# Cross-attention expert and FFN kernel: finer first normalisation groups, quarter-wise first products, a later gate, and a rebalanced FFN tail

A Trainium2 kernel in raw Bass, reviewed for correctness before it was run.

## The reference

~~~python
import numpy as np
import jax
import jax.numpy as jnp
def _softmax(x, axis=-1):
    return jax.nn.softmax(x, axis=axis)
def _gelu(x):
    return jax.nn.gelu(x, approximate=True)
def _silu(x):
    return jax.nn.silu(x)
def _sigmoid(x):
    return jax.nn.sigmoid(x)
def _layernorm(x, axis=-1, eps=1e-05):
    m = jnp.mean(x, axis=axis, keepdims=True)
    v = jnp.var(x, axis=axis, keepdims=True)
    return (x - m) / jnp.sqrt(v + eps)
def _scatter_add(tgt, idx, src, axis=0):
    return tgt.at[idx].add(src)
def _segment_sum(src, seg, n):
    return jax.ops.segment_sum(src, seg, n)
kernel_name = 'mk_xattn_ffn_d1_seqx_r8_947bfa'
def setup_inputs(seed: int=0):
    np.random.seed(seed)
    _w = jnp.asarray
    def _rec_inputs():
        import jax
        import jax.numpy as jnp
        _rk = jax.random.key(seed)
        x = -0.0005207 + 1.001 * jax.random.normal(jax.random.fold_in(_rk, 1), (16, 64, 128), jnp.float32)
        _lenS = 64 - jax.random.randint(jax.random.fold_in(_rk, 7), (16,), 0, max(1, 64 // 4) + 1, jnp.int32)
        _lenS2 = 64 - jax.random.randint(jax.random.fold_in(_rk, 8), (16,), 0, max(1, 64 // 4) + 1, jnp.int32)
        _ctx_512P = jax.random.normal(jax.random.fold_in(_rk, 11), (16, 16, 64), jnp.float32)
        _ctx_512c = jax.random.dirichlet(jax.random.fold_in(_rk, 511), 0.3 * jnp.ones((16,), jnp.float32), (16, 64))
        _ctx_512t = jnp.einsum('bsk,bkd->bsd', _ctx_512c, _ctx_512P)
        _ctx_512t = _ctx_512t * jax.lax.rsqrt(jnp.mean(jnp.square(_ctx_512t)) + 1e-12) * 0.953939
        ctx_512 = 0.502058 + 0.29099 * (_ctx_512t + 0.3 * jax.random.normal(jax.random.fold_in(_rk, 611), (16, 64, 64), jnp.float32))
        itok_BxS2xS_0_7 = jax.random.randint(jax.random.fold_in(_rk, 12), (16, 64, 64), 0, 8, jnp.int32)
        return (x, ctx_512, itok_BxS2xS_0_7)
    x, ctx_512, itok_BxS2xS_0_7 = _rec_inputs()
    def _L0_xattn_setup():
        import jax, jax.numpy as jnp
        import numpy as np
        key = jax.random.key(seed)
        k1, k2, k3, k4, k5 = jax.random.split(key, 5)
        B, K, S, E, I, D = (4, 2, 64, 8, 128, 256)
        x = jax.random.normal(k1, (B, S, I), dtype=jnp.float32)
        weights = jax.random.uniform(k2, (B, K, S), dtype=jnp.float32)
        ensembles = jax.random.randint(k3, (B, K, S), 0, E, dtype=jnp.int64)
        lim1 = float(np.sqrt(6.0 / (D + I)))
        proj_in = jax.random.uniform(k4, (E, D, I), dtype=jnp.float32, minval=-lim1, maxval=lim1)
        proj_out = jax.random.uniform(k5, (E, I, D), dtype=jnp.float32, minval=-lim1, maxval=lim1)
        return {'x': x, 'weights': weights, 'ensembles': ensembles, 'proj_in': proj_in, 'proj_out': proj_out}
    _L0_xattn_all = _L0_xattn_setup()
    _L0_xattn_in = {k: v for k, v in _L0_xattn_all.items() if k in ('proj_in', 'proj_out')}
    del _L0_xattn_all
    def _L0_ffn_setup():
        import jax, jax.numpy as jnp
        import numpy as np
        DIM = 128
        HIDDEN = 384
        SCALE = 1.0 / 127.0
        def _dequant(w_int, dtype):
            return w_int.astype(dtype) * jnp.asarray(SCALE, dtype)
        key = jax.random.key(seed)
        k_x, k_g, k_u, k_d = jax.random.split(key, 4)
        x = jax.random.normal(k_x, (4, 256, DIM), dtype=jnp.float32)
        w_gate = jax.random.randint(k_g, (HIDDEN, DIM), -127, 128, dtype=jnp.int32)
        w_up = jax.random.randint(k_u, (HIDDEN, DIM), -127, 128, dtype=jnp.int32)
        w_down = jax.random.randint(k_d, (DIM, HIDDEN), -127, 128, dtype=jnp.int32)
        return {'x': x, 'w_gate': w_gate, 'w_up': w_up, 'w_down': w_down}
    _L0_ffn_all = _L0_ffn_setup()
    _L0_ffn_in = {k: v for k, v in _L0_ffn_all.items() if k in ('w_gate', 'w_up', 'w_down')}
    del _L0_ffn_all
    return {'x': x, 'ctx_512': ctx_512, 'itok_BxS2xS_0_7': itok_BxS2xS_0_7, 'L0_xattn_proj_in': _L0_xattn_in['proj_in'], 'L0_xattn_proj_out': _L0_xattn_in['proj_out'], 'L0_ffn_w_gate': _L0_ffn_in['w_gate'], 'L0_ffn_w_up': _L0_ffn_in['w_up'], 'L0_ffn_w_down': _L0_ffn_in['w_down']}
def reference(x, ctx_512, itok_BxS2xS_0_7, L0_xattn_proj_in, L0_xattn_proj_out, L0_ffn_w_gate, L0_ffn_w_up, L0_ffn_w_down):
    import jax
    import jax.numpy as jnp
    def _L0_xattn_ref(x, weights, ensembles, proj_in, proj_out):
        import jax, jax.numpy as jnp
        import numpy as np
        E = proj_in.shape[0]
        h = jax.nn.relu(jnp.einsum('edi,bsi->bsed', proj_in, x))
        o = jnp.einsum('eid,bsed->bsei', proj_out, h)
        onehot = jax.nn.one_hot(ensembles, E, dtype=x.dtype)
        gate = jnp.einsum('bks,bkse->bse', weights, onehot)
        return jnp.einsum('bsei,bse->bsi', o, gate)
    def _L0_ffn_ref(x, w_gate, w_up, w_down):
        import jax, jax.numpy as jnp
        import numpy as np
        DIM = 128
        HIDDEN = 384
        SCALE = 1.0 / 127.0
        def _dequant(w_int, dtype):
            return w_int.astype(dtype) * jnp.asarray(SCALE, dtype)
        wg = _dequant(w_gate, x.dtype)
        wu = _dequant(w_up, x.dtype)
        wd = _dequant(w_down, x.dtype)
        gate = jnp.einsum('bsd,hd->bsh', x, wg)
        up = jnp.einsum('bsd,hd->bsh', x, wu)
        h = jax.nn.silu(gate) * up
        return jnp.einsum('bsh,dh->bsd', h, wd)
    x = x + _L0_xattn_ref(_layernorm(x, axis=-1), ctx_512, itok_BxS2xS_0_7, L0_xattn_proj_in, L0_xattn_proj_out)
    x = x + _L0_ffn_ref(_layernorm(x, axis=-1), L0_ffn_w_gate, L0_ffn_w_up, L0_ffn_w_down)
    return x
_drawn_inputs = setup_inputs
def setup_inputs(seed=0):
    import zlib
    import numpy as np
    out = dict(_drawn_inputs(seed))
    spreads = {}
    factors = {}
    for name, (base, spread) in spreads.items():
        noise = np.random.default_rng([zlib.crc32(name.encode()), seed]).standard_normal(out[name].shape)
        drawn = base * np.exp(spread * noise) if base else spread * noise
        out[name] = jnp.asarray(drawn.astype(out[name].dtype))
    for name, factor in factors.items():
        out[name] = (out[name] * factor).astype(out[name].dtype)
    return out
~~~

## The kernel before

This version passed the check below.

~~~python
import concourse.bass as bass
from concourse import mybir
from contextlib import ExitStack
def xattn_ffn_program(
    nc: bass.Bass,
    x_tok: bass.AP,
    x_feat: bass.AP,
    ctx_kt: bass.AP,
    ids_kt: bass.AP,
    w_experts: bass.AP,
    w_ffn: bass.AP,
    out_feat: bass.AP,
):
    f32 = mybir.dt.float32
    f32r = mybir.dt.float32r
    i32 = mybir.dt.int32
    ALU = mybir.AluOpType
    ACT = mybir.ActivationFunctionType
    P = 128
    E = w_experts.shape[1]
    T = x_feat.shape[1]
    N = 512
    Q = N // 2
    HALVES = T // N
    TILES = T // P
    TPH = N // P
    STEPS = HALVES * E
    CH = w_experts.shape[2] // 2 // P
    M = STEPS * CH
    HR = 4
    LAG = 2
    MR = 3
    FC = w_ffn.shape[1] // 3 // P
    QUARTERS = T // Q
    K = QUARTERS * FC
    BY_POOL = K // 2
    GROUPS = [range(0, TPH), range(TPH, TILES), range(TILES, TILES + TPH),
              range(TILES + TPH, TILES + TPH + 2), range(TILES + TPH + 2, 2 * TILES)]
    BY_DVE = [2, 0, 0, 2, 0]
    WARM = 12
    EPS = 1e-5
    SCALE = 1.0 / 127.0
    with ExitStack() as ctx:
        def sb(name, shape, dt=f32):
            return ctx.enter_context(nc.sbuf_tensor(name, shape, dt))
        def bank(name):
            return ctx.enter_context(nc.psum_tensor(name, [P, N], f32))
        def sem(name):
            return ctx.enter_context(nc.semaphore(name))
        xt = sb("xt", [P, TILES, P])
        acc = sb("acc", [P, T])
        cw = sb("cw", [P, T])
        ids = sb("ids", [P, T], i32)
        we = sb("we", [P, E, 2 * CH * P])
        wf = sb("wf", [P, 3 * FC * P], i32)
        ident = sb("ident", [P, P])
        ones = sb("ones", [P, P], f32r)
        zero = sb("zero", [P, N], f32r)
        neg_half = sb("neg_half", [P, TPH])
        table = sb("table", [P, 1])
        stats = sb("stats", [P, 2 * TILES, 6])
        mv = sb("mv", [P, 2 * TILES, 2])
        veps = sb("veps", [P, 2 * TILES])
        rstd = sb("rstd", [P, 2 * TILES])
        shift = sb("shift", [P, 2 * TILES])
        xn = sb("xn", [P, 2 * TILES, P])
        nh = sb("nh", [P, 2 * T], f32r)
        nl = sb("nl", [P, 2 * T], f32r)
        weh = sb("weh", [P, E, 2 * CH * P], f32r)
        wel = sb("wel", [P, E, 2 * CH * P], f32r)
        wff = sb("wff", [P, 3 * FC * P])
        wfh = sb("wfh", [P, 3 * FC * P], f32r)
        wfl = sb("wfl", [P, 3 * FC * P], f32r)
        chl = sb("chl", [P, T], f32r)
        msk = sb("msk", [P, MR, N], f32r)
        gbc = sb("gbc", [P, 2, N])
        gated = sb("gated", [P, 2, N])
        hh = sb("hh", [P, HR, N], f32r)
        hl = sb("hl", [P, HR, N], f32r)
        sg = sb("sg", [P, HR, Q])
        prod = sb("prod", [P, HR, Q])
        fh = sb("fh", [P, K, Q], f32r)
        fl = sb("fl", [P, K, Q], f32r)
        res = sb("res", [P, T])
        hid = [bank(f"hid{i}") for i in range(HR)]
        outp = [bank(f"outp{i}") for i in range(2)]
        gate_ps = bank("gate_ps")
        tr_ps = bank("tr_ps")
        x0_in = [sem(f"x0_in{i}") for i in range(2)]
        x1_in = sem("x1_in")
        cw_in = [sem(f"cw_in{h}") for h in range(HALVES)]
        ids_in = [sem(f"ids_in{h}") for h in range(HALVES)]
        we_in = [sem(f"we_in{e}") for e in range(E)]
        wf_in = sem("wf_in")
        acc_in = sem("acc_in")
        zero_ready = sem("zero_ready")
        zeroed = sem("zeroed")
        ones_ready = sem("ones_ready")
        ident_ready = sem("ident_ready")
        stats_ready = sem("stats_ready")
        aggr_ready = sem("aggr_ready")
        veps_ready = sem("veps_ready")
        rstd_ready = sem("rstd_ready")
        shift_ready = sem("shift_ready")
        y_turned = sem("y_turned")
        n_turned = sem("n_turned")
        norm_ready = sem("norm_ready")
        norm_act_ready = sem("norm_act_ready")
        nh_ready = sem("nh_ready")
        nl_ready = sem("nl_ready")
        w_float = sem("w_float")
        w_hi = sem("w_hi")
        w_lo = sem("w_lo")
        chi_ready = sem("chi_ready")
        chl_ready = sem("chl_ready")
        mask_ready = sem("mask_ready")
        gate_done = sem("gate_done")
        gbc_ready = sem("gbc_ready")
        hid_done = sem("hid_done")
        hh_ready = sem("hh_ready")
        hl_ready = sem("hl_ready")
        out_done = sem("out_done")
        gated_ready = sem("gated_ready")
        acc_done = sem("acc_done")
        acc_last = sem("acc_last")
        up_done = sem("up_done")
        sg_ready = sem("sg_ready")
        prod_ready = sem("prod_ready")
        fh_ready = sem("fh_ready")
        fl_pool_ready = sem("fl_pool_ready")
        fl_ready = sem("fl_ready")
        down_done = sem("down_done")
        res_ready = sem("res_ready")
        stored = sem("stored")
        block = ctx.enter_context(nc.Block())
        def half(t, h):
            return t[:, h * N:(h + 1) * N]
        def quarter(t, q):
            return t[:, q * Q:(q + 1) * Q]
        def group_cols(g):
            return slice(GROUPS[g].start * P, GROUPS[g].stop * P)
        def group_bank(g):
            return gate_ps if g == len(GROUPS) - 1 else tr_ps
        def turned_tile(g, i):
            b = i - GROUPS[g].start
            return group_bank(g)[:, b * P:(b + 1) * P]
        def ffn_block(b):
            return slice(b * FC * P, (b + 1) * FC * P)
        @block.sync
        def _(sp):
            def load_routing(h):
                sp.dma_start(half(cw, h), half(ctx_kt, h)).then_inc(cw_in[h], 16)
                sp.dma_start(half(ids, h), half(ids_kt, h)).then_inc(ids_in[h], 16)
            def load_expert(e):
                sp.dma_start(we[:, e, :], w_experts[:, e, :]).then_inc(we_in[e], 16)
            for i in range(2):
                sp.dma_start(xt[:, 2 * i:2 * i + 2, :], x_tok[:, 2 * i:2 * i + 2, :]).then_inc(x0_in[i], 16)
            load_expert(0)
            load_routing(0)
            load_expert(1)
            sp.dma_start(xt[:, TPH:TILES, :], x_tok[:, TPH:TILES, :]).then_inc(x1_in, 16)
            load_expert(2)
            sp.dma_start(acc[:, :], x_feat).then_inc(acc_in, 16)
            for e in range(3, E):
                load_expert(e)
            load_routing(1)
            sp.dma_start(wf[:, :], w_ffn).then_inc(wf_in, 16)
            for q in range(QUARTERS):
                sp.wait_ge(res_ready, q + 1)
                sp.dma_start(quarter(out_feat, q), quarter(res, q)).then_inc(stored, 16)
            sp.wait_ge(stored, 16 * QUARTERS)
        @block.gpsimd
        def _(pool):
            def lo_expert(e):
                pool.wait_ge(w_hi, e + 1)
                nc.gpsimd.tensor_tensor(wel[:, e, :], we[:, e, :], weh[:, e, :].bitcast(f32),
                                        ALU.subtract).then_inc(w_lo, 1)
            def lo_ffn(b):
                pool.wait_ge(w_float, b + 1)
                pool.wait_ge(w_hi, E + b + 1)
                c = ffn_block(b)
                nc.gpsimd.tensor_tensor(wfl[:, c], wff[:, c], wfh[:, c].bitcast(f32),
                                        ALU.subtract).then_inc(w_lo, 1)
            def reciprocal_root(g):
                pool.wait_ge(veps_ready, g + 1)
                r = slice(GROUPS[g].start, GROUPS[g].stop)
                nc.gpsimd.tensor_tensor(rstd[:, r], veps[:, r], neg_half[:, 0:len(GROUPS[g])],
                                        ALU.pow).then_inc(rstd_ready, 1)
            def accumulate(n, c=slice(0, N)):
                if n == 0:
                    pool.wait_ge(acc_in, 16)
                else:
                    pool.wait_ge(acc_done, n)
                pool.wait_ge(gated_ready, n + 1)
                a = half(acc, n // E)[:, c]
                nc.gpsimd.tensor_tensor(a, a, gated[:, n % 2, c], ALU.add).then_inc(acc_done, 1)
            def lo_prod(k):
                pool.wait_ge(fh_ready, k + 1)
                nc.gpsimd.tensor_tensor(fl[:, k, :], prod[:, k % HR, :], fh[:, k, :].bitcast(f32),
                                        ALU.subtract).then_inc(fl_pool_ready, 1)
            nc.gpsimd.memset(zero[:, :].bitcast(f32), 0.0).then_inc(zero_ready, 1)
            nc.gpsimd.memset(ident[:, :], 0.0).then_inc(zeroed, 1)
            nc.gpsimd.memset(neg_half[:, :], -0.5).then_inc(zeroed, 1)
            nc.gpsimd.memset(ones[:, :].bitcast(f32), 1.0).then_inc(ones_ready, 1)
            pool.wait_ge(zeroed, 2)
            nc.gpsimd.affine_select(out=ident[:, :], in_=ident[:, :], compare_op=ALU.not_equal, fill=1.0,
                                    base=0, pattern=[[-1, P]], channel_multiplier=1).then_inc(ident_ready, 1)
            reciprocal_root(0)
            for e in range(3):
                lo_expert(e)
            for n in range(STEPS - 1):
                if n + 3 < E:
                    lo_expert(n + 3)
                if E + 3 <= n < E + 6:
                    lo_ffn(n - E - 3)
                if n == 0:
                    reciprocal_root(1)
                accumulate(n, slice(0, N) if n < STEPS - 2 else slice(Q, N))
                if n == E:
                    reciprocal_root(2)
            reciprocal_root(3)
            lo_prod(0)
            reciprocal_root(4)
            for k in range(1, BY_POOL):
                lo_prod(k)
        @block.scalar
        def _(act):
            def hi_expert(e):
                act.wait_ge(we_in[e], 16)
                nc.scalar.activation(weh[:, e, :], we[:, e, :], ACT.Copy).then_inc(w_hi, 1)
            def hi_ffn(b):
                act.wait_ge(wf_in, 16)
                c = ffn_block(b)
                nc.scalar.activation(wff[:, c], wf[:, c], ACT.Copy).then_inc(w_float, 1)
                nc.scalar.activation(wfh[:, c], wf[:, c], ACT.Copy).then_inc(w_hi, 1)
            def normalise(g):
                act.wait_ge(shift_ready, g + 1)
                act.wait_ge(rstd_ready, g + 1)
                for i in GROUPS[g][BY_DVE[g]:]:
                    src = xt[:, i, :] if i < TILES else turned_tile(g, i)
                    nc.scalar.activation(xn[:, i, :], src, ACT.Identity, bias=shift[:, i:i + 1],
                                         scale=rstd[:, i:i + 1]).then_inc(norm_act_ready, 1)
            def hi_norm(g):
                act.wait_ge(n_turned, g + 1)
                c = group_cols(g)
                nc.scalar.activation(nh[:, c], group_bank(g)[:, 0:c.stop - c.start],
                                     ACT.Copy).then_inc(nh_ready, 1)
            def gate_copy(n):
                act.wait_ge(gate_done, n + 1)
                if n >= 2:
                    act.wait_ge(gated_ready, n - 1)
                nc.scalar.activation(gbc[:, n % 2, :], gate_ps[:, :], ACT.Copy).then_inc(gbc_ready, 1)
            def hi_hidden(m):
                act.wait_ge(hid_done, m + 1)
                if m >= HR:
                    act.wait_ge(out_done, m - HR + 1)
                nc.scalar.activation(hh[:, m % HR, :], hid[m % HR][:, :], ACT.Relu).then_inc(hh_ready, 1)
            def silu(k):
                act.wait_ge(up_done, k + 1)
                if k >= HR:
                    act.wait_ge(prod_ready, k - HR + 1)
                nc.scalar.activation(sg[:, k % HR, :], hid[k % HR][:, 0:Q], ACT.Silu,
                                     scale=SCALE).then_inc(sg_ready, 1)
            def hi_prod(k):
                act.wait_ge(prod_ready, k + 1)
                nc.scalar.activation(fh[:, k, :], prod[:, k % HR, :], ACT.Copy).then_inc(fh_ready, 1)
            act.wait_ge(ones_ready, 1)
            nc.scalar.activation(table[:, :], ones[:, 0:1].bitcast(f32), ACT.Silu)
            hi_expert(0)
            normalise(0)
            hi_expert(1)
            hi_norm(0)
            hi_expert(2)
            for m in range(M):
                if m == 8:
                    normalise(1)
                if m == 12:
                    hi_norm(1)
                if m == 24:
                    normalise(2)
                if m == 28:
                    hi_norm(2)
                hi_hidden(m)
                if m % CH == 0:
                    gate_copy(m // CH)
                else:
                    n = m // CH
                    if n + 3 < E:
                        hi_expert(n + 3)
                    if E <= n + 1 < E + 3:
                        hi_ffn(n + 1 - E)
            silu(0)
            silu(1)
            hi_prod(0)
            silu(2)
            hi_prod(1)
            silu(3)
            hi_prod(2)
            hi_norm(3)
            normalise(4)
            silu(4)
            hi_prod(3)
            silu(5)
            hi_prod(4)
            hi_norm(4)
            hi_prod(5)
            silu(6)
            for k in range(7, K):
                silu(k)
                hi_prod(k - 1)
            hi_prod(K - 1)
        @block.vector
        def _(dve):
            def layernorm_stats(g):
                if g == 1:
                    dve.wait_ge(x1_in, 16)
                if g >= 2:
                    dve.wait_ge(y_turned, g - 1)
                for i in GROUPS[g]:
                    if g == 0 and i % 2 == 0:
                        dve.wait_ge(x0_in[i // 2], 16)
                    src = xt[:, i, :] if i < TILES else turned_tile(g, i)
                    nc.vector.bn_stats(stats[:, i, :], src).then_inc(stats_ready, 1)
                for i in GROUPS[g]:
                    dve.wait_ge(stats_ready, i + 1)
                    nc.vector.bn_aggr(mv[:, i, :], stats[:, i, :]).then_inc(aggr_ready, 1)
                dve.wait_ge(aggr_ready, GROUPS[g].stop)
                r = slice(GROUPS[g].start, GROUPS[g].stop)
                nc.vector.tensor_scalar(veps[:, r], mv[:, r, 1], EPS, None, ALU.add).then_inc(veps_ready, 1)
            def normalise(g):
                dve.wait_ge(rstd_ready, g + 1)
                r = slice(GROUPS[g].start, GROUPS[g].stop)
                nc.vector.scalar_tensor_tensor(out=shift[:, r], in0=mv[:, r, 0], scalar=-1.0, in1=rstd[:, r],
                                               op0=ALU.mult, op1=ALU.mult).then_inc(shift_ready, 1)
                for i in GROUPS[g][:BY_DVE[g]]:
                    src = xt[:, i, :] if i < TILES else turned_tile(g, i)
                    nc.vector.tensor_scalar(xn[:, i, :], src, mv[:, i, 0:1], rstd[:, i:i + 1],
                                            ALU.subtract, ALU.mult).then_inc(norm_ready, 1)
            def lo_norm(g):
                dve.wait_ge(nh_ready, g + 1)
                c = group_cols(g)
                nc.vector.tensor_tensor(nl[:, c], group_bank(g)[:, 0:c.stop - c.start], nh[:, c].bitcast(f32),
                                        ALU.subtract).then_inc(nl_ready, 1)
            def split_routing(h):
                dve.wait_ge(cw_in[h], 16)
                nc.vector.tensor_copy(half(chl, h), half(cw, h)).then_inc(chi_ready, 1)
                dve.wait_ge(chi_ready, h + 1)
                low = half(chl, h)[P // 2:P, :]
                nc.vector.tensor_tensor(low, half(cw, h)[P // 2:P, :], low.bitcast(f32),
                                        ALU.subtract).then_inc(chl_ready, 1)
            def mask(n):
                h = n // E
                if n % E == 0:
                    dve.wait_ge(ids_in[h], 16)
                    dve.wait_ge(chl_ready, h + 1)
                if n >= MR:
                    dve.wait_ge(gate_done, n - MR + 1)
                nc.vector.scalar_tensor_tensor(out=msk[:, n % MR, :], in0=half(ids, h), scalar=float(n % E),
                                               in1=half(chl, h).bitcast(f32),
                                               op0=ALU.is_equal, op1=ALU.mult).then_inc(mask_ready, 1)
            def lo_hidden(m):
                dve.wait_ge(hh_ready, m + 1)
                nc.vector.scalar_tensor_tensor(out=hl[:, m % HR, :], in0=hid[m % HR][:, :], scalar=0.0,
                                               in1=hh[:, m % HR, :].bitcast(f32),
                                               op0=ALU.max, op1=ALU.subtract).then_inc(hl_ready, 1)
            def apply_gate(n, c=slice(0, N)):
                dve.wait_ge(out_done, CH * (n + 1))
                dve.wait_ge(gbc_ready, n + 1)
                if n >= 2:
                    dve.wait_ge(acc_done, n - 1)
                nc.vector.tensor_tensor(gated[:, n % 2, c], outp[n % 2][:, c], gbc[:, n % 2, c],
                                        ALU.mult).then_inc(gated_ready, 1)
            def accumulate(n, c):
                a = half(acc, n // E)[:, c]
                nc.vector.tensor_tensor(a, a, gated[:, n % 2, c], ALU.add).then_inc(acc_last, 1)
            def multiply(k):
                dve.wait_ge(sg_ready, k + 1)
                if k >= HR:
                    if k - HR < BY_POOL:
                        dve.wait_ge(fl_pool_ready, k - HR + 1)
                    else:
                        dve.wait_ge(fl_ready, k - HR - BY_POOL + 1)
                nc.vector.tensor_tensor(prod[:, k % HR, :], hid[k % HR][:, Q:N], sg[:, k % HR, :],
                                        ALU.mult).then_inc(prod_ready, 1)
            def lo_prod(k):
                dve.wait_ge(fh_ready, k + 1)
                nc.vector.tensor_tensor(fl[:, k, :], prod[:, k % HR, :], fh[:, k, :].bitcast(f32),
                                        ALU.subtract).then_inc(fl_ready, 1)
            def finish(q):
                dve.wait_ge(down_done, FC * (q + 1))
                nc.vector.scalar_tensor_tensor(out=quarter(res, q), in0=outp[q % 2][:, 0:Q],
                                               scalar=SCALE * SCALE, in1=quarter(acc, q),
                                               op0=ALU.mult, op1=ALU.add).then_inc(res_ready, 1)
            left, right = slice(0, Q), slice(Q, N)
            layernorm_stats(0)
            normalise(0)
            split_routing(0)
            mask(0)
            lo_norm(0)
            mask(1)
            for m in range(M):
                if m == 3:
                    layernorm_stats(1)
                if m == 7:
                    normalise(1)
                if m == 8:
                    split_routing(1)
                if m == 13:
                    lo_norm(1)
                if m == 20:
                    layernorm_stats(2)
                if m == 23:
                    normalise(2)
                if m == 29:
                    lo_norm(2)
                lo_hidden(m)
                if m % CH == 0:
                    if m // CH + 2 < STEPS:
                        mask(m // CH + 2)
                elif m >= 3:
                    apply_gate((m - 3) // CH)
            dve.wait_ge(acc_done, STEPS - 2)
            dve.wait_ge(gated_ready, STEPS - 1)
            accumulate(STEPS - 2, left)
            apply_gate(STEPS - 1, left)
            dve.wait_ge(acc_last, 1)
            dve.wait_ge(gated_ready, STEPS)
            accumulate(STEPS - 1, left)
            apply_gate(STEPS - 1, right)
            dve.wait_ge(acc_done, STEPS - 1)
            dve.wait_ge(gated_ready, STEPS + 1)
            accumulate(STEPS - 1, right)
            multiply(0)
            layernorm_stats(3)
            multiply(1)
            layernorm_stats(4)
            multiply(2)
            normalise(3)
            multiply(3)
            lo_norm(3)
            normalise(4)
            multiply(4)
            multiply(5)
            lo_norm(4)
            multiply(6)
            for k in range(7, K):
                multiply(k)
                lo_prod(k - 1)
                if k in (8, 9):
                    finish(k - 8)
                if k == K - 1:
                    finish(2)
            lo_prod(K - 1)
            finish(3)
        @block.tensor
        def _(pe):
            def warm_up():
                pe.wait_ge(zero_ready, 1)
                for _ in range(WARM):
                    nc.tensor.matmul(outp[1][:, :], zero[:, 0:P], zero[:, :], start=True, stop=True)
            def turn_norm(g):
                if g == 0:
                    pe.wait_ge(ident_ready, 1)
                elif g == 1:
                    pe.wait_ge(nl_ready, 1)
                if BY_DVE[g]:
                    pe.wait_ge(norm_ready, sum(BY_DVE[:g + 1]))
                if BY_DVE[g] < len(GROUPS[g]):
                    pe.wait_ge(norm_act_ready, GROUPS[g].stop - sum(BY_DVE[:g + 1]))
                for i in GROUPS[g]:
                    last = nc.tensor.transpose(turned_tile(g, i), xn[:, i, :], ident[:, :])
                last.then_inc(n_turned, 1)
            def turn_y(g):
                if g == 4:
                    pe.wait_ge(gbc_ready, STEPS)
                else:
                    pe.wait_ge(nl_ready, g)
                if g == 2:
                    pe.wait_ge(acc_done, E)
                else:
                    pe.wait_ge(acc_last, g - 1)
                for i in GROUPS[g]:
                    c = (i - TILES) * P
                    last = nc.tensor.transpose(turned_tile(g, i), acc[:, c:c + P], ident[:, :])
                last.then_inc(y_turned, 1)
            def gate(n):
                if n == 0:
                    pe.wait_ge(ones_ready, 1)
                else:
                    pe.wait_ge(gbc_ready, n)
                pe.wait_ge(mask_ready, n + 1)
                nc.tensor.matmul(gate_ps[:, :], ones[:, :], msk[:, n % MR, :],
                                 start=True, stop=True).then_inc(gate_done, 1)
            def by_hi(dst, wh, wl, xh, start=True):
                nc.tensor.matmul(dst, wh, xh, start=start, stop=False)
                nc.tensor.matmul(dst, wl, xh, start=False, stop=False)
            def by_lo(dst, wh, xl, stop=True):
                return nc.tensor.matmul(dst, wh, xl, start=False, stop=stop)
            def first_product(m):
                n, c = m // CH, m % CH
                h, e = n // E, n % E
                if c == 0 and h == 0:
                    pe.wait_ge(w_lo, e + 1)
                if c == 0 and e == 0:
                    pe.wait_ge(nh_ready, h + 1)
                if m >= HR:
                    pe.wait_ge(hl_ready, m - HR + 1)
                w = slice(c * P, (c + 1) * P)
                by_hi(hid[m % HR][:, :], weh[:, e, w], wel[:, e, w], half(nh, h))
                if c == 0 and e == 0:
                    pe.wait_ge(nl_ready, h + 1)
                by_lo(hid[m % HR][:, :], weh[:, e, w], half(nl, h)).then_inc(hid_done, 1)
            def second_product(m):
                n, c = m // CH, m % CH
                e = n % E
                if c == 0 and n >= 2:
                    pe.wait_ge(gated_ready, n - 1)
                pe.wait_ge(hh_ready, m + 1)
                w = slice((CH + c) * P, (CH + c + 1) * P)
                by_hi(outp[n % 2][:, :], weh[:, e, w], wel[:, e, w], hh[:, m % HR, :], start=(c == 0))
                pe.wait_ge(hl_ready, m + 1)
                by_lo(outp[n % 2][:, :], weh[:, e, w], hl[:, m % HR, :],
                      stop=(c == CH - 1)).then_inc(out_done, 1)
            def gate_up(k):
                q, c = k // FC, k % FC
                if k == 0:
                    pe.wait_ge(w_lo, E + 3)
                if k < HR:
                    pe.wait_ge(hl_ready, M - HR + k + 1)
                else:
                    pe.wait_ge(prod_ready, k - HR + 1)
                if c == 0:
                    pe.wait_ge(nh_ready, max(3, q + 2))
                    pe.wait_ge(nl_ready, max(3, q + 2))
                xh, xl = (quarter(t, QUARTERS + q) for t in (nh, nl))
                for b in range(2):
                    w = slice((b * FC + c) * P, (b * FC + c + 1) * P)
                    dst = quarter(hid[k % HR], b)
                    by_hi(dst, wfh[:, w], wfl[:, w], xh)
                    last = by_lo(dst, wfh[:, w], xl)
                last.then_inc(up_done, 1)
            def down(k):
                q, c = k // FC, k % FC
                if c == 0:
                    if q == 0:
                        pe.wait_ge(gated_ready, STEPS - 1)
                    elif q == 1:
                        pe.wait_ge(gated_ready, STEPS + 1)
                    else:
                        pe.wait_ge(res_ready, q - 1)
                w = slice((2 * FC + c) * P, (2 * FC + c + 1) * P)
                dst = outp[q % 2][:, 0:Q]
                pe.wait_ge(fh_ready, k + 1)
                by_hi(dst, wfh[:, w], wfl[:, w], fh[:, k, :], start=(c == 0))
                if k < BY_POOL:
                    pe.wait_ge(fl_pool_ready, k + 1)
                else:
                    pe.wait_ge(fl_ready, k - BY_POOL + 1)
                by_lo(dst, wfh[:, w], fl[:, k, :], stop=(c == FC - 1)).then_inc(down_done, 1)
            warm_up()
            turn_norm(0)
            for m in range(M + LAG):
                if m == 12:
                    turn_norm(1)
                if m == 20:
                    turn_y(2)
                if m == 28:
                    turn_norm(2)
                if m < M:
                    first_product(m)
                    if m % CH == 0:
                        gate(m // CH)
                if m >= LAG:
                    second_product(m - LAG)
            gate_up(0)
            gate_up(1)
            turn_y(3)
            gate_up(2)
            turn_y(4)
            gate_up(3)
            gate_up(4)
            gate_up(5)
            down(0)
            turn_norm(3)
            down(1)
            gate_up(6)
            down(2)
            turn_norm(4)
            gate_up(7)
            down(3)
            gate_up(8)
            down(4)
            gate_up(9)
            down(5)
            gate_up(10)
            down(6)
            gate_up(11)
            for k in range(7, K):
                down(k)
def kernel(x, ctx_512, itok_BxS2xS_0_7, L0_xattn_proj_in, L0_xattn_proj_out,
           L0_ffn_w_gate, L0_ffn_w_up, L0_ffn_w_down):
    import numpy as np
    import concourse.bacc as bacc
    from concourse import mybir
    from concourse.bass_utils import run_bass_kernel_spmd
    P = 128
    x = np.asarray(x)
    B, S, D = x.shape
    T = B * S
    win, wout = np.asarray(L0_xattn_proj_in), np.asarray(L0_xattn_proj_out)
    E, HID, _ = win.shape
    CH = HID // P
    rows = x.reshape(T, D)
    w_experts = np.concatenate(
        [win.transpose(2, 0, 1), wout.reshape(E, D, CH, P).transpose(3, 0, 2, 1).reshape(P, E, CH * D)], axis=2)
    down = np.asarray(L0_ffn_w_down).T
    w_ffn = np.concatenate(
        [np.asarray(L0_ffn_w_gate).T, np.asarray(L0_ffn_w_up).T,
         down.reshape(-1, P, D).transpose(1, 0, 2).reshape(P, -1)], axis=1)
    def choices_first(a):
        a = np.asarray(a).transpose(1, 0, 2).reshape(-1, T)
        return np.concatenate([a, a], axis=0)
    arrays = {
        "x_tok": rows.reshape(T // P, P, D).transpose(1, 0, 2),
        "x_feat": rows.T,
        "ctx_kt": choices_first(ctx_512),
        "ids_kt": choices_first(itok_BxS2xS_0_7),
        "w_experts": w_experts,
        "w_ffn": w_ffn,
    }
    arrays = {k: np.ascontiguousarray(v) for k, v in arrays.items()}
    nc = bacc.Bacc("TRN2", target_bir_lowering=False, num_devices=1)
    ins = [nc.dram_tensor(k, v.shape, mybir.dt.from_np(v.dtype), kind="ExternalInput").ap()
           for k, v in arrays.items()]
    out = nc.dram_tensor("out_feat", (D, T), mybir.dt.float32, kind="ExternalOutput").ap()
    xattn_ffn_program(nc, *ins, out)
    r = run_bass_kernel_spmd(nc, [arrays], core_ids=[0])
    return np.ascontiguousarray(r.results[0]["out_feat"].T).reshape(B, S, D)
~~~

## The change

The change shortens the start by normalising the first four token tiles as two groups of two, turning them in separate PSUM banks and running the first expert's products quarter by quarter as each group arrives. The low halves of the first two experts are published in two pieces, and the routing masks and gate matmul move later so that they no longer hold up the first products. In the FFN tail the vector engine takes the last two high-part copies itself, and the order of products, transposes and finishes is rearranged to keep the engines busy.

~~~diff
--- before.py
+++ after.py
@@ -32,13 +32,16 @@
     MR = 3
     FC = w_ffn.shape[1] // 3 // P
     QUARTERS = T // Q
     K = QUARTERS * FC
+    HI_BY_DVE = (K - 2, K - 1)
     BY_POOL = K // 2
-    GROUPS = [range(0, TPH), range(TPH, TILES), range(TILES, TILES + TPH),
+    GROUPS = [range(0, 2), range(2, TPH), range(TPH, TILES), range(TILES, TILES + TPH),
               range(TILES + TPH, TILES + TPH + 2), range(TILES + TPH + 2, 2 * TILES)]
-    BY_DVE = [2, 0, 0, 2, 0]
-    WARM = 12
+    BEHIND = 3
+    OTHER_BANK = (1, 5)
+    BY_DVE = [2, 2, 0, 0, 2, 0]
+    WARM = 9
     EPS = 1e-5
     SCALE = 1.0 / 127.0
     with ExitStack() as ctx:
         def sb(name, shape, dt=f32):
@@ -139,9 +142,9 @@
             return t[:, q * Q:(q + 1) * Q]
         def group_cols(g):
             return slice(GROUPS[g].start * P, GROUPS[g].stop * P)
         def group_bank(g):
-            return gate_ps if g == len(GROUPS) - 1 else tr_ps
+            return gate_ps if g in OTHER_BANK else tr_ps
         def turned_tile(g, i):
             b = i - GROUPS[g].start
             return group_bank(g)[:, b * P:(b + 1) * P]
         def ffn_block(b):
@@ -155,14 +158,15 @@
                 sp.dma_start(we[:, e, :], w_experts[:, e, :]).then_inc(we_in[e], 16)
             for i in range(2):
                 sp.dma_start(xt[:, 2 * i:2 * i + 2, :], x_tok[:, 2 * i:2 * i + 2, :]).then_inc(x0_in[i], 16)
             load_expert(0)
+            load_expert(1)
             load_routing(0)
-            load_expert(1)
+            load_expert(2)
             sp.dma_start(xt[:, TPH:TILES, :], x_tok[:, TPH:TILES, :]).then_inc(x1_in, 16)
-            load_expert(2)
+            load_expert(3)
             sp.dma_start(acc[:, :], x_feat).then_inc(acc_in, 16)
-            for e in range(3, E):
+            for e in range(4, E):
                 load_expert(e)
             load_routing(1)
             sp.dma_start(wf[:, :], w_ffn).then_inc(wf_in, 16)
             for q in range(QUARTERS):
@@ -172,10 +176,12 @@
         @block.gpsimd
         def _(pool):
             def lo_expert(e):
                 pool.wait_ge(w_hi, e + 1)
-                nc.gpsimd.tensor_tensor(wel[:, e, :], we[:, e, :], weh[:, e, :].bitcast(f32),
-                                        ALU.subtract).then_inc(w_lo, 1)
+                for parts in ((0, 1), (1, 2)) if e < 2 else ((0, 2),):
+                    c = slice(parts[0] * CH * P, parts[1] * CH * P)
+                    nc.gpsimd.tensor_tensor(wel[:, e, c], we[:, e, c], weh[:, e, c].bitcast(f32),
+                                            ALU.subtract).then_inc(w_lo, parts[1] - parts[0])
             def lo_ffn(b):
                 pool.wait_ge(w_float, b + 1)
                 pool.wait_ge(w_hi, E + b + 1)
                 c = ffn_block(b)
@@ -205,23 +211,24 @@
             pool.wait_ge(zeroed, 2)
             nc.gpsimd.affine_select(out=ident[:, :], in_=ident[:, :], compare_op=ALU.not_equal, fill=1.0,
                                     base=0, pattern=[[-1, P]], channel_multiplier=1).then_inc(ident_ready, 1)
             reciprocal_root(0)
+            reciprocal_root(1)
             for e in range(3):
                 lo_expert(e)
             for n in range(STEPS - 1):
                 if n + 3 < E:
                     lo_expert(n + 3)
                 if E + 3 <= n < E + 6:
                     lo_ffn(n - E - 3)
                 if n == 0:
-                    reciprocal_root(1)
+                    reciprocal_root(2)
                 accumulate(n, slice(0, N) if n < STEPS - 2 else slice(Q, N))
                 if n == E:
-                    reciprocal_root(2)
-            reciprocal_root(3)
+                    reciprocal_root(3)
+            reciprocal_root(4)
             lo_prod(0)
-            reciprocal_root(4)
+            reciprocal_root(5)
             for k in range(1, BY_POOL):
                 lo_prod(k)
         @block.scalar
         def _(act):
@@ -266,60 +273,60 @@
                 nc.scalar.activation(fh[:, k, :], prod[:, k % HR, :], ACT.Copy).then_inc(fh_ready, 1)
             act.wait_ge(ones_ready, 1)
             nc.scalar.activation(table[:, :], ones[:, 0:1].bitcast(f32), ACT.Silu)
             hi_expert(0)
-            normalise(0)
             hi_expert(1)
             hi_norm(0)
-            hi_expert(2)
+            hi_norm(1)
             for m in range(M):
                 if m == 8:
-                    normalise(1)
+                    normalise(2)
                 if m == 12:
-                    hi_norm(1)
+                    hi_norm(2)
                 if m == 24:
-                    normalise(2)
+                    normalise(3)
                 if m == 28:
-                    hi_norm(2)
+                    hi_norm(3)
                 hi_hidden(m)
-                if m % CH == 0:
-                    gate_copy(m // CH)
-                else:
+                if m == 0:
+                    hi_expert(2)
+                if m % CH:
                     n = m // CH
+                    if n >= 1:
+                        gate_copy(n - 1)
                     if n + 3 < E:
                         hi_expert(n + 3)
                     if E <= n + 1 < E + 3:
                         hi_ffn(n + 1 - E)
+            gate_copy(STEPS - 1)
             silu(0)
             silu(1)
             hi_prod(0)
             silu(2)
             hi_prod(1)
             silu(3)
             hi_prod(2)
-            hi_norm(3)
-            normalise(4)
             silu(4)
+            hi_norm(4)
+            normalise(5)
             hi_prod(3)
             silu(5)
             hi_prod(4)
-            hi_norm(4)
+            hi_norm(5)
             hi_prod(5)
             silu(6)
             for k in range(7, K):
                 silu(k)
-                hi_prod(k - 1)
-            hi_prod(K - 1)
+                if k - 1 not in HI_BY_DVE:
+                    hi_prod(k - 1)
         @block.vector
         def _(dve):
             def layernorm_stats(g):
-                if g == 1:
-                    dve.wait_ge(x1_in, 16)
-                if g >= 2:
-                    dve.wait_ge(y_turned, g - 1)
+                if g >= BEHIND:
+                    dve.wait_ge(y_turned, g - BEHIND + 1)
+                else:
+                    dve.wait_ge((*x0_in, x1_in)[g], 16)
                 for i in GROUPS[g]:
-                    if g == 0 and i % 2 == 0:
-                        dve.wait_ge(x0_in[i // 2], 16)
                     src = xt[:, i, :] if i < TILES else turned_tile(g, i)
                     nc.vector.bn_stats(stats[:, i, :], src).then_inc(stats_ready, 1)
                 for i in GROUPS[g]:
                     dve.wait_ge(stats_ready, i + 1)
@@ -382,8 +389,10 @@
                         dve.wait_ge(fl_ready, k - HR - BY_POOL + 1)
                 nc.vector.tensor_tensor(prod[:, k % HR, :], hid[k % HR][:, Q:N], sg[:, k % HR, :],
                                         ALU.mult).then_inc(prod_ready, 1)
             def lo_prod(k):
+                if k in HI_BY_DVE:
+                    nc.vector.tensor_copy(fh[:, k, :], prod[:, k % HR, :]).then_inc(fh_ready, 1)
                 dve.wait_ge(fh_ready, k + 1)
                 nc.vector.tensor_tensor(fl[:, k, :], prod[:, k % HR, :], fh[:, k, :].bitcast(f32),
                                         ALU.subtract).then_inc(fl_ready, 1)
             def finish(q):
@@ -392,66 +401,65 @@
                                                scalar=SCALE * SCALE, in1=quarter(acc, q),
                                                op0=ALU.mult, op1=ALU.add).then_inc(res_ready, 1)
             left, right = slice(0, Q), slice(Q, N)
             layernorm_stats(0)
+            layernorm_stats(1)
             normalise(0)
+            normalise(1)
+            lo_norm(0)
+            lo_norm(1)
             split_routing(0)
-            mask(0)
-            lo_norm(0)
-            mask(1)
             for m in range(M):
-                if m == 3:
-                    layernorm_stats(1)
+                if m == 4:
+                    layernorm_stats(2)
                 if m == 7:
-                    normalise(1)
-                if m == 8:
+                    normalise(2)
+                if m == 9:
                     split_routing(1)
                 if m == 13:
-                    lo_norm(1)
+                    lo_norm(2)
                 if m == 20:
-                    layernorm_stats(2)
+                    layernorm_stats(3)
                 if m == 23:
-                    normalise(2)
+                    normalise(3)
                 if m == 29:
-                    lo_norm(2)
+                    lo_norm(3)
                 lo_hidden(m)
                 if m % CH == 0:
-                    if m // CH + 2 < STEPS:
-                        mask(m // CH + 2)
+                    mask(m // CH)
                 elif m >= 3:
                     apply_gate((m - 3) // CH)
+            apply_gate(STEPS - 1, left)
             dve.wait_ge(acc_done, STEPS - 2)
             dve.wait_ge(gated_ready, STEPS - 1)
             accumulate(STEPS - 2, left)
-            apply_gate(STEPS - 1, left)
+            apply_gate(STEPS - 1, right)
             dve.wait_ge(acc_last, 1)
             dve.wait_ge(gated_ready, STEPS)
             accumulate(STEPS - 1, left)
-            apply_gate(STEPS - 1, right)
             dve.wait_ge(acc_done, STEPS - 1)
             dve.wait_ge(gated_ready, STEPS + 1)
             accumulate(STEPS - 1, right)
             multiply(0)
-            layernorm_stats(3)
+            layernorm_stats(4)
             multiply(1)
-            layernorm_stats(4)
+            layernorm_stats(5)
             multiply(2)
-            normalise(3)
+            normalise(4)
             multiply(3)
-            lo_norm(3)
-            normalise(4)
+            normalise(5)
             multiply(4)
+            lo_norm(4)
             multiply(5)
-            lo_norm(4)
+            lo_norm(5)
             multiply(6)
             for k in range(7, K):
                 multiply(k)
                 lo_prod(k - 1)
                 if k in (8, 9):
                     finish(k - 8)
-                if k == K - 1:
-                    finish(2)
             lo_prod(K - 1)
+            finish(2)
             finish(3)
         @block.tensor
         def _(pe):
             def warm_up():
@@ -460,9 +468,9 @@
                     nc.tensor.matmul(outp[1][:, :], zero[:, 0:P], zero[:, :], start=True, stop=True)
             def turn_norm(g):
                 if g == 0:
                     pe.wait_ge(ident_ready, 1)
-                elif g == 1:
+                elif g == 2:
                     pe.wait_ge(nl_ready, 1)
                 if BY_DVE[g]:
                     pe.wait_ge(norm_ready, sum(BY_DVE[:g + 1]))
                 if BY_DVE[g] < len(GROUPS[g]):
@@ -470,23 +478,24 @@
                 for i in GROUPS[g]:
                     last = nc.tensor.transpose(turned_tile(g, i), xn[:, i, :], ident[:, :])
                 last.then_inc(n_turned, 1)
             def turn_y(g):
-                if g == 4:
+                if g in OTHER_BANK:
                     pe.wait_ge(gbc_ready, STEPS)
                 else:
                     pe.wait_ge(nl_ready, g)
-                if g == 2:
+                if g == BEHIND:
                     pe.wait_ge(acc_done, E)
                 else:
-                    pe.wait_ge(acc_last, g - 1)
+                    pe.wait_ge(acc_last, g - BEHIND + 1)
                 for i in GROUPS[g]:
                     c = (i - TILES) * P
                     last = nc.tensor.transpose(turned_tile(g, i), acc[:, c:c + P], ident[:, :])
                 last.then_inc(y_turned, 1)
             def gate(n):
                 if n == 0:
                     pe.wait_ge(ones_ready, 1)
+                    pe.wait_ge(nl_ready, 2)
                 else:
                     pe.wait_ge(gbc_ready, n)
                 pe.wait_ge(mask_ready, n + 1)
                 nc.tensor.matmul(gate_ps[:, :], ones[:, :], msk[:, n % MR, :],
@@ -495,25 +504,41 @@
                 nc.tensor.matmul(dst, wh, xh, start=start, stop=False)
                 nc.tensor.matmul(dst, wl, xh, start=False, stop=False)
             def by_lo(dst, wh, xl, stop=True):
                 return nc.tensor.matmul(dst, wh, xl, start=False, stop=stop)
+            def first_products_by_quarters():
+                pe.wait_ge(w_lo, 1)
+                for q in range(2):
+                    pe.wait_ge(nh_ready, q + 1)
+                    for m in range(CH):
+                        w = slice(m * P, (m + 1) * P)
+                        by_hi(quarter(hid[m], q), weh[:, 0, w], wel[:, 0, w], quarter(nh, q))
+                        if m == 0:
+                            pe.wait_ge(nl_ready, q + 1)
+                        last = by_lo(quarter(hid[m], q), weh[:, 0, w], quarter(nl, q))
+                        if q == 1:
+                            last.then_inc(hid_done, 1)
+                    if q == 0:
+                        turn_norm(1)
             def first_product(m):
                 n, c = m // CH, m % CH
                 h, e = n // E, n % E
                 if c == 0 and h == 0:
-                    pe.wait_ge(w_lo, e + 1)
+                    pe.wait_ge(w_lo, 2 * e + 1)
                 if c == 0 and e == 0:
-                    pe.wait_ge(nh_ready, h + 1)
+                    pe.wait_ge(nh_ready, BEHIND)
                 if m >= HR:
                     pe.wait_ge(hl_ready, m - HR + 1)
                 w = slice(c * P, (c + 1) * P)
                 by_hi(hid[m % HR][:, :], weh[:, e, w], wel[:, e, w], half(nh, h))
                 if c == 0 and e == 0:
-                    pe.wait_ge(nl_ready, h + 1)
+                    pe.wait_ge(nl_ready, BEHIND)
                 by_lo(hid[m % HR][:, :], weh[:, e, w], half(nl, h)).then_inc(hid_done, 1)
             def second_product(m):
                 n, c = m // CH, m % CH
                 e = n % E
+                if c == 0 and n < E:
+                    pe.wait_ge(w_lo, 2 * e + 2)
                 if c == 0 and n >= 2:
                     pe.wait_ge(gated_ready, n - 1)
                 pe.wait_ge(hh_ready, m + 1)
                 w = slice((CH + c) * P, (CH + c + 1) * P)
@@ -523,16 +548,16 @@
                       stop=(c == CH - 1)).then_inc(out_done, 1)
             def gate_up(k):
                 q, c = k // FC, k % FC
                 if k == 0:
-                    pe.wait_ge(w_lo, E + 3)
+                    pe.wait_ge(w_lo, 2 * E + 3)
                 if k < HR:
                     pe.wait_ge(hl_ready, M - HR + k + 1)
                 else:
                     pe.wait_ge(prod_ready, k - HR + 1)
                 if c == 0:
-                    pe.wait_ge(nh_ready, max(3, q + 2))
-                    pe.wait_ge(nl_ready, max(3, q + 2))
+                    pe.wait_ge(nh_ready, BEHIND + max(1, q))
+                    pe.wait_ge(nl_ready, BEHIND + max(1, q))
                 xh, xl = (quarter(t, QUARTERS + q) for t in (nh, nl))
                 for b in range(2):
                     w = slice((b * FC + c) * P, (b * FC + c + 1) * P)
                     dst = quarter(hid[k % HR], b)
@@ -558,45 +583,43 @@
                     pe.wait_ge(fl_ready, k - BY_POOL + 1)
                 by_lo(dst, wfh[:, w], fl[:, k, :], stop=(c == FC - 1)).then_inc(down_done, 1)
             warm_up()
             turn_norm(0)
-            for m in range(M + LAG):
+            first_products_by_quarters()
+            for m in range(CH, M + LAG):
                 if m == 12:
-                    turn_norm(1)
+                    turn_norm(2)
                 if m == 20:
-                    turn_y(2)
+                    turn_y(3)
                 if m == 28:
-                    turn_norm(2)
+                    turn_norm(3)
                 if m < M:
                     first_product(m)
-                    if m % CH == 0:
-                        gate(m // CH)
-                if m >= LAG:
-                    second_product(m - LAG)
+                second_product(m - LAG)
+                if m % CH == 0:
+                    gate(m // CH - 1)
             gate_up(0)
             gate_up(1)
-            turn_y(3)
             gate_up(2)
             turn_y(4)
             gate_up(3)
+            turn_y(5)
             gate_up(4)
             gate_up(5)
             down(0)
-            turn_norm(3)
+            turn_norm(4)
             down(1)
             gate_up(6)
             down(2)
-            turn_norm(4)
+            turn_norm(5)
             gate_up(7)
+            gate_up(8)
             down(3)
-            gate_up(8)
             down(4)
-            gate_up(9)
             down(5)
-            gate_up(10)
-            down(6)
-            gate_up(11)
-            for k in range(7, K):
+            for k in range(9, K):
+                gate_up(k)
+            for k in range(6, K):
                 down(k)
 def kernel(x, ctx_512, itok_BxS2xS_0_7, L0_xattn_proj_in, L0_xattn_proj_out,
            L0_ffn_w_gate, L0_ffn_w_up, L0_ffn_w_down):
     import numpy as np
~~~

## The check

The check is the build for the chip, then a run in the instruction-level simulator with its race detector on. The run must end, and the outputs must be finite and agree with the reference within bounds. The ways it can end:

A. it passes
B. a data race: two accesses to the same memory (SBUF, PSUM or DRAM) that nothing orders, a PSUM bank conflict among them
C. a semaphore race: a wait that different increments can meet, or an increment or clear that is not ordered with a wait and can change what the wait sees
D. deadlock or hang: instructions wait on each other for ever, whether the build finds the cycle, the simulator stops, or the run times out
E. NaN or inf turns up in an output or on the way
F. wrong values: finite, but they differ from the reference by more than the check allows
G. a read of memory that was never written or still holds another tile's data, or an access out of bounds
H. the build refuses the kernel: no space, an operand or instruction that the hardware rules do not allow, or a check of the builder such as low-precision accumulation
I. the chip stops the program with an error

## The review, before the run

Sizes used: T=1024, E=8, STEPS=16, CH=2, M=32, HR=4, FC=3, K=12, BY_POOL=6. Groups hold tiles 0-1, 2-3, 4-7, 8-11, 12-13 and 14-15.

**Same-engine hand-over of `prod` (least trusted).** `lo_prod(k)` for k = 10 and 11 now starts with `nc.vector.tensor_copy(fh[:, k, :], prod[:, k % HR, :])`. `multiply(k)` writes that slot on the same engine. Before, ACT's `hi_prod` waited on `prod_ready`, and DVE then waited on `fh_ready`, so the write had completed.

- DVE order at the end is multiply(10), sub(9), multiply(11), copy(10), sub(10), copy(11), sub(11).
- Waits between multiply(10) and copy(10) are `fh_ready`≥10, `sg_ready`≥12 and `fl_ready`≥2.
- `fh_ready`≥10 comes from `hi_prod(9)`, which saw only `prod_ready`≥10; multiply(10) is the 11th increment.
- `sg_ready`≥12 comes from silu(11), which needs `prod_ready`≥8 and `gate_up(11)`, which also needs 8.
- `fl_ready`≥2 is lo_prod(7), which is older than multiply(10).
- No instruction on any engine waits for `prod_ready`≥11.

Only queue order separates the write of `prod[:, 2, :]` from its read. Every other DVE read-after-write here has a wait (among them `stats_ready`, `aggr_ready`, `chi_ready`, `gated_ready`, `acc_last`). The Trainium skill's VectorE page says a same-engine read-after-write is not made safe by the drain. It also says one intervening op removed the stale read on silicon, so the value is probably right. A detector that works from semaphores would still report the pair. copy(11) is better placed: the `fh_ready`≥11 wait is met by copy(10), which follows multiply(11).

**`fh_ready` with two producers.** ACT gives 1 to 10. DVE waits for ≥10 in lo_prod(9) before it adds 11 and 12. The increments are ordered, so no wait can be met by the wrong one.

**`w_lo`.** Experts 0 and 1 add 1+1, later ones add 2, and FFN blocks add 1. First products wait for 2e+1, second products for 2e+2 and `gate_up` for 19; all match. The single `then_inc` of 2 is new on a compute instruction. The skill's overview describes compute increments as 1, so a builder refusal is a small risk.

**`gate_ps` and `tr_ps`.** turn_norm(1) uses `gate_ps`, and gate(0) waits for `nl_ready`≥2, so both readers are done. turn_norm(2) waits for `nl_ready`≥1. turn_y(3) and turn_y(4) wait for `nl_ready`≥3 and ≥4. turn_y(5) waits for `gbc_ready`≥16. turn_norm(4) is covered by `norm_ready`≥6, and turn_norm(5) by `norm_act_ready`≥10, behind `shift_ready`. Safe.

**Quarter products.** `start=True` on the second quarter of `hid[m]` clears the bank's written bits. The first quarter is already complete and is not added to again. `hid_done` rises only after q==1. Safe.

**Normalisation counts.** `norm_ready` targets are 2, 4, 6. `norm_act_ready` targets are 4, 8, 10. ACT normalises only groups 2, 3 and 5, which agrees. `nh_ready` and `nl_ready` at `BEHIND + max(1, q)` give 4, 4, 5, 6. Correct.

**Gate pipeline.** gate(n) runs at PE trip 2n+2, mask(n) at DVE trip 2n, gate_copy(n) at ACT trip 2n+3 and apply_gate(n) at DVE trip 2n+3. gate_copy(15) follows the ACT loop. Each wait points to an earlier or same-trip event, so there is no cycle.

**Final accumulation.** `gated_ready` reaches 15, 16, 17 for steps 14, 15-left and 15-right, and `acc_last` reaches 1, 2, 3. Pool adds only the right part of step 14, so the halves are disjoint.

**FFN tail.** down(0) waits for `gated_ready`≥15, down(3) for 17, and down(6) and down(9) for `res_ready` 1 and 2, which finish(0) and finish(1) give inside the DVE loop. gate_up(9..11) need `prod_ready` 6 to 8 only. No deadlock found.

**Start-up.** ACT's hi_expert(2) now follows hi_hidden(0), which needs only `w_lo`≥1 and the first two groups. Pool reaches that first piece before waiting for expert 2. Safe.

Numerics of the `fh` and `fl` split are unchanged; the `fh` copy rounds to float32r and the subtraction uses the rounded value.

Chances: A 0.33, B 0.53, C 0.02, D 0.02, E 0.01, F 0.02, G 0.01, H 0.05, I 0.01.
Forecast: B

## The result

The version failed with a data race.

~~~text
RaceCondition: Single-core race (core 0)
READ(prod) without proper synchronization with prior op WRITE(prod) which is DVE instruction #144, but this READ is only synchronized with DVE instructions through #141.
Prior Instruction I-747 : DVE TensorTensor wait:S[fl_ready]>=1 out=[dt.float32@prod_set+512:[[1024, 128], [1, 256]]] in=[dt.float32@hid2_set+256:[[512, 128], [1, 256]], dt.float32@sg_set+512:[[1024, 128], [1, 256]]] op=AluOpType.mult  update:S[prod_ready]++1
Current Instruction I-753 : DVE TensorCopy out=[dt.float32r@fh_set+2560:[[3072, 128], [1, 256]]] in=[dt.float32@prod_set+512:[[1024, 128], [1, 256]]]  update:S[fh_ready]++1
~~~

## The repair

A later version passed the same check. Against the failing version:

~~~diff
--- before.py
+++ after.py
@@ -391,6 +391,7 @@
                                         ALU.mult).then_inc(prod_ready, 1)
             def lo_prod(k):
                 if k in HI_BY_DVE:
+                    dve.wait_ge(prod_ready, k + 1)
                     nc.vector.tensor_copy(fh[:, k, :], prod[:, k % HR, :]).then_inc(fh_ready, 1)
                 dve.wait_ge(fh_ready, k + 1)
                 nc.vector.tensor_tensor(fl[:, k, :], prod[:, k % HR, :], fh[:, k, :].bitcast(f32),
~~~

## Why

The fault is a same-engine read-after-write on `prod` that no semaphore orders. The change sets `HI_BY_DVE = (K - 2, K - 1)`, which is (10, 11). It takes those two steps away from ACT with `if k - 1 not in HI_BY_DVE:` and drops the closing `hi_prod(K - 1)`. In `lo_prod`, DVE now does the copy itself:

`nc.vector.tensor_copy(fh[:, k, :], prod[:, k % HR, :]).then_inc(fh_ready, 1)`

For k = 10, nothing in front of that copy waits for the write of `prod`. Before the change, `hi_prod(k)` on ACT waited for `prod_ready` ≥ k + 1. DVE then waited for `fh_ready` ≥ k + 1. That round trip proved to DVE that its own earlier `multiply(k)` had completed, and the change removed it along with the ACT copy.

The message fits this exactly.

- The copy writes `fh_set+2560`, and 2560 / 256 = 10, so it is the copy of `lo_prod(10)`.
- It reads `prod_set+512`, which is slot 2, and 10 % 4 = 2.
- The prior write waits for `fl_ready` ≥ 1. `multiply(k)` waits for k - HR - BY_POOL + 1 = k - 9, so k = 10.

Counting DVE compute instructions from 1 in code order gives the two numbers.

- Everything up to and including `lo_norm(5)` makes 134, and `multiply(6)` is 135.
- The k = 7 trip adds two (136, 137).
- The k = 8 trip adds `multiply(8)`, `lo_prod(7)` and `finish(0)` (138 to 140).
- The k = 9 trip adds `multiply(9)` as #141, `lo_prod(8)` as #142 and `finish(1)` as #143.
- `multiply(10)` is #144.
- The subtraction of `lo_prod(9)` is #145, `multiply(11)` is #146 and the copy is #147.

"Through #141" is the best that the waits before the copy can prove. `lo_prod(9)` waits for `fh_ready` ≥ 10, which comes from ACT's `hi_prod(9)`. That step waited for `prod_ready` ≥ 10, which is `multiply(9)`, #141.

The two waits of `multiply(11)` prove no more. `sg_ready` ≥ 12 leads back to `silu(11)` and `gate_up(11)`, whose own waits ask for `prod_ready` ≥ 8; `silu(11)` also follows `hi_prod(9)` in ACT's queue, which gives #141 again. `fl_ready` ≥ 2 is the subtraction of `lo_prod(7)`, #139. The write, #144, lies beyond all of them.

The repair adds one line, `dve.wait_ge(prod_ready, k + 1)`, before the copy. For k = 10 it asks for 11, and `multiply(10)` gives the eleventh increment. The increment fires when the multiply completes, so the wait orders the actual write before the read. It cures the fault and does not merely silence the check. It cannot hang, because the multiply stands earlier in the same queue. No other line differs between the failing and the passing version, so the rest of the change needed no correction for this check.

The same line also guards `lo_prod(11)`. There the code already has a wait, which orders the pair if DVE instructions complete in queue order. The subtraction of `lo_prod(10)` waits for `fh_ready` ≥ 11, given by the copy at #147, which follows `multiply(11)` at #146. Whether the detector would have accepted that pair with the wait applied for k = 10 only was not run.

No chip run is shown, and the failing run does not show that the value read was stale.

## On a chip

By the Trainium skill's page on VectorE, queue order and the drain do not make a same-engine read-after-write safe, so the hazard is real in kind and could show as a stale tail of `prod` copied into `fh`. Here two DVE instructions stand between the write and the read, and that page reports that one intervening op removed the stale read in its measurements, so harm in this place is unlikely but not excluded. No chip run of this kernel is shown.

## The review in hindsight

The review forecast B and named the failing pair. The step that decided it was listing every wait between `multiply(10)` and the copy and tracing each back to the `prod_ready` value behind it: "`fh_ready`≥10 comes from `hi_prod(9)`, which saw only `prod_ready`≥10; multiply(10) is the 11th increment." That is the "through #141" of the message.

It also checked that "No instruction on any engine waits for `prod_ready`≥11", which closed the possibility of an indirect order through that semaphore. It told the second copy from the first, noting that copy(11) is better placed, behind the wait for `fh_ready`≥11. It kept the likely behaviour on silicon apart from what a semaphore-based detector would report, and that led to B over A.

The small risk it gave to the `w_lo` increment of 2 did not come true: the passing version keeps that line.

## What to carry to other kernels

When a step moves from another engine onto the engine that produced its input, the old cross-engine round trip goes with it, and that may have been the only proof that the producer had completed. Look for the wait on the producer's own semaphore in front of the moved instruction, even though both sit in one queue. For each wait that remains, trace which increment of the producer it proves, and compare that number with the increment of the write being read.
